# A change to a kernel

A Trainium2 kernel in Tile for eight cores. Each change is traced through the code before it is run; then its result is given, and at the end why.

## The inputs

From the reference program:

~~~python
kernel_name = 'mk_early_fusion_d1_tok_img256_r4_ef3f9c'
~~~

The reference program's inputs, by name, type and shape, before any split over the cores:

~~~text
x: bfloat16 [64, 64, 64, 1]
txt: bfloat16 [64, 32, 64]
L0_tok_p_w: bfloat16 [32, 3]
L0_tok_p_b: bfloat16 [32]
L0_tok_fw: bfloat16 [4, 2, 32, 32, 12, 12, 2]
L0_tok_w1_w: bfloat16 [4, 32, 32]
L0_tok_w1_b: bfloat16 [4, 32]
L0_tok_w2_w: bfloat16 [4, 32, 32]
L0_tok_w2_b: bfloat16 [4, 32]
L0_tok_q1_w: bfloat16 [4, 32]
L0_tok_q1_b: bfloat16 [4]
L0_tok_q2_w: bfloat16 [1, 4]
L0_tok_q2_b: bfloat16 [1]
L0_ffn_Wg: bfloat16 [64, 8]
L0_ffn_bg: bfloat16 [8]
L0_ffn_bias: bfloat16 [8]
L0_ffn_W1: bfloat16 [8, 64, 128]
L0_ffn_b1: bfloat16 [8, 128]
L0_ffn_W2: bfloat16 [8, 128, 64]
L0_ffn_b2: bfloat16 [8, 64]
~~~

## The kernel

This version passes the check below. Parts that the changes do not touch are left out, as marked.

~~~python
import numpy as np
import ml_dtypes
from concourse import mybir, bass
import concourse.tile as tile
BF = mybir.dt.bfloat16
F32 = mybir.dt.float32
F16 = mybir.dt.float16
ACTF = mybir.ActivationFunctionType
ALU = mybir.AluOpType
AX = mybir.AxisListType
SH = ("core_a", "core_b", "hbm")
GROUPS = [list(range(8))]
def input_shard_spec():
    return {"x": (SH, None, None, None), "txt": (SH, None, None)}
def _consts():
    bf = ml_dtypes.bfloat16
    f = {}
    n = np.arange(64)
    kx = np.concatenate([np.arange(12), np.arange(52, 64)])
    ky = np.arange(12)
    phx = 2 * np.pi * np.outer(kx, n) / 64
    phy = 2 * np.pi * np.outer(ky, n) / 64
    cx, sx = np.cos(phx) / 8, np.sin(phx) / 8
    cy, sy = np.cos(phy) / 8, np.sin(phy) / 8
    E = np.zeros((4, 32, 2, 2, 64))
# ... lines 26 to 83 left out
    U = np.zeros((2, 64, 65))
# ... lines 85 to 90 left out
    GX = np.fft.rfft2(np.broadcast_to(lin[:, None], (64, 64)), norm="ortho")
    GY = np.fft.rfft2(np.broadcast_to(lin[None, :], (64, 64)), norm="ortho")
# ... lines 93 to 101 left out
    row = np.tile(lin, 8)
# ... lines 103 to 109 left out
    M = np.zeros((2, 64, 2, 64))
# ... lines 111 to 126 left out
    gyp = np.tile(gy, (4, 1)).astype(np.float32)
    return c16, off16, cb, offb, cg, cs, gyp
def kernel(tc, ins, outs):
# ... lines 130 to 138 left out
    ET = mybir.EngineType
    from contextlib import ExitStack
    with ExitStack() as es:
        cp = es.enter_context(tc.sbuf_pool(name="cp", bufs=1))
        wp = es.enter_context(tc.sbuf_pool(name="wp", bufs=2))
# ... lines 144 to 147 left out
        def G(shape, dt=F32):
            cnt[0] += 1
            return gp.tile(shape, dt, name=f"g{cnt[0]}", tag="g")
        def QB():
            cnt[0] += 1
            return qp.tile([128, 512], F32, name=f"q{cnt[0]}", tag="Q")
        x_sb = cp.tile([128, 4, 64], BF, name="x_sb")
        nc.sync.dma_start(out=x_sb[:], in_=ins["x"].rearrange("(q b) x y o -> (b x) q (y o)", b=2))
        c16 = cp.tile([128, c16_np.shape[1]], F16, name="c16s")
        nc.scalar.dma_start(out=c16[:], in_=c16_d[:, :])
        warm = cp.tile([1, 1], F32, name="warm")
        nc.vector.memset(warm[:], 0.0)
        nc.scalar.activation(warm[:], warm[:], ACTF.Exp)
        cb = cp.tile([128, cb_np.shape[1]], BF, name="cbs")
        cg = cp.tile([5, cg_np.shape[1]], BF, name="cgs")
        cs = cp.tile([32, cs_np.shape[1]], BF, name="css")
        def C16(k):
            o, n = off16[k]
            return c16[:, o:o + n]
        def CB(k):
            o, n = offb[k]
            return cb[:, o:o + n]
        pw = ins["L0_tok_p_w"]
        pw0b = cp.tile([128, 32, 3], BF, name="pw0b")
        nc.sync.dma_start(out=pw0b[:].rearrange("p i c -> p (i c)"),
                          in_=pw.rearrange("i c -> (i c)").unsqueeze(0).to_broadcast([128, 96]))
        prow = cp.tile([5, 32], BF, name="prow")
        for a in range(2):
            nc.gpsimd.dma_start(out=prow[a * 2:a * 2 + 2], in_=pw[:, 1:3].rearrange("i c -> c i"))
        nc.gpsimd.dma_start(out=prow[4:5], in_=ins["L0_tok_p_b"].unsqueeze(0))
        nc.sync.dma_start(out=cg[:], in_=cg_d[:, :])
        fw = ins["L0_tok_fw"]
        wr = []
        def load_fw(l, behind=None):
            raw = wp.tile([128, 32, 72, 2], BF, name="raw", tag="raw")
            if behind is not None:
                nc.vector.tensor_copy(raw[:, 0, 0, :], behind[:, 0, 0:2])
            for h in range(2):
                for mh in range(2):
                    g0 = (h * 2 + mh) * 32
                    nc.sync.dma_start(
                        out=raw[g0:g0 + 32].rearrange("p o m c -> p o (m c)"),
                        in_=fw[l, h, :, :, mh * 6:(mh + 1) * 6].rearrange("i o x y c -> i o (x y c)"),
                    )
            return raw
        def sort_fw(l, raw):
            w = wp.tile([128, 72, 32, 2], BF, name=f"wr{l}", tag="wr")
            src = raw[:].rearrange("p o m c -> p o (m c)").bitcast(F32).rearrange("p o m -> p m o")
            dst = w[:].rearrange("p m o c -> p m (o c)").bitcast(F32)
            if l == 0:
                nc.vector.tensor_copy(dst[:, 0:38], src[:, 0:38])
                nc.scalar.copy(dst[:, 38:61], src[:, 38:61])
                nc.gpsimd.tensor_copy(dst[:, 61:72], src[:, 61:72])
            else:
                for a in range(0, 72, 12):
                    nc.gpsimd.tensor_copy(dst[:, a:a + 12], src[:, a:a + 12])
            wr.append(w)
        raw0 = load_fw(0)
        w1n = cp.tile([32, 4, 32], BF, name="w1n")
        txt_sb = cp.tile([128, 2, 64], BF, name="txt_sb")
        txt_r = ins["txt"].rearrange("b (q s) d -> (b q) (s d)", s=2)
        nc.gpsimd.dma_start(out=txt_sb[:].rearrange("p s d -> p (s d)"), in_=txt_r)
        nc.gpsimd.dma_start(out=w1n[:], in_=ins["L0_tok_w1_w"].rearrange("l o i -> o l i"))
        nc.gpsimd.dma_start(out=cb[:], in_=cb_d[:, :])
        brow = cp.tile([128, 4, 64], BF, name="brow")
        nc.vector.memset(brow[:].rearrange("p l n -> p (l n)").bitcast(F32), 0.0)
        nc.gpsimd.dma_start(out=brow[0:1, :, 0:32], in_=ins["L0_tok_w1_b"].unsqueeze(0))
        w2n = cp.tile([32, 4, 32], BF, name="w2n")
        nc.gpsimd.dma_start(out=w2n[:], in_=ins["L0_tok_w2_w"].rearrange("l o i -> o l i"))
        w2br = cp.tile([1, 4, 32], BF, name="w2br")
        nc.scalar.dma_start(out=w2br[:], in_=ins["L0_tok_w2_b"].unsqueeze(0))
        pcol = cp.tile([32, 8], BF, name="pcol")
        q1T = cp.tile([32, 4], BF, name="q1T")
        nc.scalar.dma_start(out=q1T[:], in_=ins["L0_tok_q1_w"].rearrange("m i -> i m"))
        nc.scalar.dma_start(out=pcol[:, 0:3], in_=pw[:, :])
        nc.scalar.dma_start(out=pcol[:, 3:4], in_=ins["L0_tok_p_b"].unsqueeze(1))
        P_sb, D_sb = [], []
        for h in range(2):
            p_ = cp.tile([128, 2, 3, 8, 32], BF, name=f"P_sb{h}")
            nc.vector.memset(p_[:].rearrange("p u g j k -> p (u g j k)").bitcast(F32), 0.0)
            P_sb.append(p_)
            d = cp.tile([128, 2, 16, 16, 2], BF, name=f"D_sb{h}")
            nc.gpsimd.memset(d[:].rearrange("p c q k o -> p (c q k o)").bitcast(F32), 0.0)
            D_sb.append(d)
        Xbd = [cp.tile([128, 4, 18, 4, 8], BF, name=f"Xbd{h}") for h in range(2)]
        nc.vector.memset(Xbd[0][:].rearrange("p q n g j -> p (q n g j)").bitcast(F32), 0.0)
        nc.gpsimd.memset(Xbd[1][:].rearrange("p q n g j -> p (q n g j)").bitcast(F32), 0.0)
        load = [0.0, 0.0]
        def pick(n):
            a, d = load[0] + 60 + 0.833 * n, load[1] + 75 + 1.04 * n
            if a <= d:
                load[0] = a
                return 0
            load[1] = d
            return 1
        def ev(o, i, n, relu=False):
            if pick(n) == 0:
                if relu:
                    nc.scalar.activation(o, i, ACTF.Relu)
                else:
                    nc.scalar.copy(o, i)
            elif relu:
                nc.vector.tensor_scalar(o, i, 0.0, None, op0=ALU.max)
            else:
                nc.vector.tensor_copy(o, i)
        L0w = cp.tile([128, 24, 32], BF, name="L0w")
        nc.vector.tensor_tensor(
            L0w[:], C16("Y0").unsqueeze(2).to_broadcast([128, 24, 32]),
            pw0b[:, :, 0].unsqueeze(1).to_broadcast([128, 24, 32]), op=ALU.mult)
        t0 = [G([128, 96]) for _ in range(2)]
        for bp in range(4):
            for b2 in range(2):
                for ri in range(2):
                    nc.tensor.matmul(
                        t0[b2][ri * 64:ri * 64 + 64, bp * 24:bp * 24 + 24],
                        x_sb[b2 * 64:b2 * 64 + 64, bp, :],
                        C16("F0")[b2 * 64:b2 * 64 + 64, ri * 24:ri * 24 + 24],
                        start=True, stop=True)
        T0 = cp.tile([128, 24, 4, 2], BF, name="T0")
        for b2 in range(2):
            (nc.scalar.copy if b2 else nc.vector.tensor_copy)(
                T0[:, :, :, b2], t0[b2][:].rearrange("p (q k) -> p k q", k=24))
        X_sb = [[cp.tile([128, 4, 144], BF, name=f"X_sb{i}{h}") for h in range(2)] for i in range(2)]
        hps = [G([128, 288]) for _ in range(4)]
        for q in range(4):
            for g in range(4):
                nc.tensor.matmul(
                    hps[q][g * 32:g * 32 + 32, :], prow[:, :],
                    cg[0:5, (g * 4 + q) * 36:(g * 4 + q) * 36 + 36].unsqueeze(2).to_broadcast([5, 36, 8]),
                    start=True, stop=True, tile_position=(0, g * 32))
        for q in range(4):
            for g3 in range(3):
                for c in range(2):
                    for g in range(4):
# ... lines 282 to 284 left out
                        nc.tensor.matmul(
                            o, L0w[:, ky * 2 + c, :],
                            T0[:, g * 6:g * 6 + 6].rearrange("p k q b -> p k (q b)"),
                            start=False, stop=True, skip_group_check=True)
        def spread(i, h):
            for g in range(4):
                o = Xbd[h][g * 32:g * 32 + 32, :, :, g].rearrange("p q n j -> p (q n) j").bitcast(F32)
                s_ = X_sb[i][h][g * 32:g * 32 + 32].rearrange("p q (n j) -> p (q n) j", j=8).bitcast(F32)
                if g % 2:
                    nc.scalar.copy(o, s_)
                    load[0] += 330
                else:
                    nc.vector.tensor_copy(o, s_)
                    load[1] += 220
        for h in range(2):
# ... lines 300 to 302 left out
            spread(0, h)
        nc.gpsimd.dma_start(out=pcol[:, 4:8], in_=ins["L0_tok_w2_b"].rearrange("l i -> i l"))
        nc.gpsimd.dma_start(out=cs[:], in_=cs_d[:, :])
        q1b = cp.tile([128, 1], BF, name="q1b")
        q2p = cp.tile([128, 1], BF, name="q2p")
        nc.gpsimd.dma_start(out=q1b[:], in_=ins["L0_tok_q1_b"].unsqueeze(1).to_broadcast([4, 32]))
        nc.gpsimd.dma_start(out=q2p[:], in_=ins["L0_tok_q2_w"].rearrange("o m -> m o").to_broadcast([4, 32]))
        q2b = cp.tile([128, 1], BF, name="q2b")
        nc.gpsimd.dma_start(out=q2b[:], in_=ins["L0_tok_q2_b"].unsqueeze(0).to_broadcast([128, 1]))
        gyp = cp.tile([128, 2], F32, name="gyp")
        nc.gpsimd.dma_start(out=gyp[:], in_=gy_d[:, :])
        raws = {}
        def load_after(l):
            raws[l] = load_fw(l, X_sb[0][0])
        w1e = cp.tile([32, 4, 2, 32, 2], BF, name="w1e")
        for t in range(2):
            nc.vector.tensor_copy(w1e[:, :, t], w1n[:].unsqueeze(3).to_broadcast([32, 4, 32, 2]))
        w2e = cp.tile([32, 4, 4, 32], BF, name="w2e")
        V = cp.tile([128, 4, 2, 4, 32], BF, name="V")
        def prep_V():
            vps = G([128, 4, 32])
            for l in range(4):
                nc.tensor.matmul(vps[:, l], w1e[:, l].rearrange("p t o c -> p (t o c)"), CB("I")[0:32, 0:32], start=True, stop=True)
            for l in range(4):
                nc.vector.tensor_tensor(
                    V[:, l].rearrange("p a b o -> p (a b) o"), vps[:, l].unsqueeze(1).to_broadcast([128, 8, 32]),
                    CB("mV").unsqueeze(2).to_broadcast([128, 8, 32]), op=ALU.mult)
        W2T = cp.tile([128, 4, 32], BF, name="W2T")
        lA = []
        A_sb = cp.tile([32, 16], BF, name="A_sb")
        Abc = cp.tile([128, 16, 16], BF, name="Abc")
        Q = [None, None]
        qbias = cp.tile([128, 2], F32, name="qbias")
        q2blk = cp.tile([128, 32], BF, name="q2blk")
        q2pf = cp.tile([128, 2], F32, name="q2pf")
        def prep_w2():
            for l in range(4):
                nc.vector.tensor_copy(w2e[:, l], w2n[:, l].unsqueeze(1).to_broadcast([32, 4, 32]))
            w2ps = G([128, 4, 32])
            for l in range(4):
                nc.tensor.matmul(w2ps[:, l], w2e[:, l].rearrange("p r c -> p (r c)"), CB("I")[0:32, 0:32], start=True, stop=True)
            nc.scalar.copy(W2T[:], w2ps[:])
        def prep_A():
            aps = G([32, 16])
            for l in range(4):
                nc.tensor.matmul(aps[:, l * 4:l * 4 + 4], w2n[:, l], q1T[:], start=True, stop=True)
            nc.vector.tensor_copy(A_sb[:], aps[:])
            abc = G([128, 16, 16])
            for q in range(16):
                nc.tensor.matmul(abc[:, q], cs[:, q * 128:q * 128 + 128], A_sb[:], start=True, stop=True)
            nc.scalar.copy(Abc[:], abc[:])
        def make_lA(l):
            t = cp.tile([128, 16, 4, 32], BF, name=f"lA{l}")
            for q in range(0, 16, 4):
                nc.gpsimd.tensor_tensor(
                    t[:, q:q + 4],
                    Abc[:, q:q + 4, l * 4:l * 4 + 4].unsqueeze(3).to_broadcast([128, 4, 4, 32]),
                    CB("mY").unsqueeze(1).unsqueeze(1).to_broadcast([128, 4, 4, 32]), op=ALU.mult)
            lA.append(t)
        gxl = cp.tile([2, 128], BF, name="gxl")
        lX = cp.tile([64, 2, 4, 32], BF, name="lX")
        xT = cp.tile([64, 512], BF, name="xT")
        def prep_Q():
            q1e = cp.tile([32, 4, 32], BF, name="q1e")
            nc.vector.tensor_copy(q1e[:], q1T[:].unsqueeze(2).to_broadcast([32, 4, 32]))
            pw1d = cp.tile([32, 2], BF, name="pw1d")
            nc.vector.tensor_copy(pw1d[:], pcol[:, 1:2].to_broadcast([32, 2]))
            pw0e = cp.tile([32, 64], BF, name="pw0e")
            nc.vector.tensor_copy(pw0e[:], pcol[:, 0:1].to_broadcast([32, 64]))
            nc.vector.tensor_copy(q2pf[:, 0:1], q2p[:])
            nc.vector.tensor_copy(q2pf[:, 1:2], q2b[:])
            nc.vector.tensor_scalar(q2blk[:], CB("mY"), q2pf[:, 0:1], None, op0=ALU.mult)
            q1ef = q1e[:].rearrange("p m y -> p (m y)")
            xtp = G([64, 512], BF)
            for bp in range(4):
                nc.tensor.transpose(xtp[:, bp * 128:bp * 128 + 128], x_sb[:, bp, :], CB("I"))
            nc.scalar.copy(xT[:], xtp[:])
            sm = G([128, 256])
            nc.tensor.matmul(sm[:, 0:8], q1ef, pcol[:], start=True, stop=True)
            nc.tensor.matmul(sm[0:64, 8:12], pw0e[:], q1T[:], start=True, stop=True)
            nc.tensor.matmul(sm[0:2, 128:256], pw1d[:], q1ef, start=True, stop=True)
            bt = cp.tile([128, 12], F32, name="bt")
# ... lines 385 to 387 left out
            cst = cp.tile([128, 1], F32, name="cst")
            nc.vector.reduce_sum(cst[:], bt[:, 3:8], axis=AX.X)
            for m in range(4):
                nc.vector.tensor_scalar(lX[:, :, m], CB("mX")[0:64].rearrange("p (h y) -> p h y", h=2), bt[0:64, 8 + m:9 + m], None, op0=ALU.mult)
            nc.vector.tensor_tensor(cst[:], cst[:], q1b[:], op=ALU.add)
            nc.vector.tensor_scalar(qbias[:], gyp[:], bt[:, 2:3], cst[:], op0=ALU.mult, op1=ALU.add)
        def init_Q():
            for yh in range(2):
                Q[yh] = QB()
                nc.tensor.matmul(Q[yh][:], gxl[:], cg[0:2, 576:1088], start=True, stop=True, skip_group_check=True)
                nc.tensor.matmul(Q[yh][:], lX[:, yh].rearrange("p m y -> p (m y)"), xT[:], start=False, stop=True, skip_group_check=True)
        NT = 6
        h_all = cp.tile([128, NT, 64], F32, name="h_all")
        f_all = cp.tile([128, NT, 64], F32, name="f_all")
        pwc = cp.tile([128, 8], F32, name="pwc")
        nc.gpsimd.memset(pwc[:], -0.5)
        qT = cp.tile([128, NT, 128], BF, name="qT")
        Vt = {}
        Kt = {}
        def stats(src, n, nm):
            bs = wp.tile([128, n, 6], F32, name=nm + "bs", tag=nm + "bs")
            mv = wp.tile([128, n, 2], F32, name=nm + "mv", tag=nm + "mv")
            for i in range(n):
                nc.vector.bn_stats(bs[:, i], src[:, i])
            for i in range(n):
                nc.vector.bn_aggr(mv[:, i], bs[:, i])
            return mv
        def scale(src, n, nm):
            mv = stats(src, n, nm)
            var = mv[:, :, 1]
            ta = wp.tile([128, n], F32, name=nm + "ta", tag=nm + "ta")
            nc.vector.tensor_scalar(ta[:], var, 1e-5, 1e-24, op0=ALU.add, op1=ALU.mult)
            v64 = wp.tile([128, n], F32, name=nm + "v6", tag=nm + "v6")
            nc.vector.tensor_scalar(v64[:], var, 64.0, None, op0=ALU.mult)
            nc.vector.tensor_tensor(ta[:], v64[:], ta[:], op=ALU.max)
            sc = wp.tile([128, n], F32, name=nm + "sc", tag=nm + "sc")
            nc.gpsimd.tensor_tensor(sc[:], ta[:], pwc[:, 0:n], op=ALU.pow)
            return mv, v64, sc
        def keys(mv, v64, sc, t0_, n, nm, PT):
            mine = cp.tile([128, n, 64], BF, name=nm + "mine")
            mineT = cp.tile([128, n * 64], BF, name=nm + "mineT")
            ht = h_all[:, t0_:t0_ + n]
            f63 = wp.tile([128, n], F32, name=nm + "f63", tag=nm + "f63")
            nc.vector.tensor_tensor(f63[:], ht[:, :, 63], mv[:, :, 0], op=ALU.subtract)
            for i in range(n):
                nc.vector.tensor_scalar(mine[:, i], ht[:, i], mv[:, i, 0:1], sc[:, i:i + 1], op0=ALU.subtract, op1=ALU.mult)
            nc.vector.memset(mine[:, :, 63:64], 1.0)
            kp = PT()
            for i in range(n // 2):
                nc.tensor.matmul(kp[:, i * 128:i * 128 + 128], mine[:, 2 * i:2 * i + 2].rearrange("p a d -> p (a d)"), CB("I"), start=True, stop=True)
            qd = wp.tile([128, n, 64], BF, name=nm + "qd", tag=nm + "qd")
            mx = wp.tile([128, n], F32, name=nm + "mx", tag=nm + "mx")
            nc.vector.tensor_tensor(f63[:], f63[:], sc[:], op=ALU.mult)
            nc.vector.tensor_tensor(mx[:], v64[:], sc[:], op=ALU.mult)
            nc.vector.tensor_tensor(qd[:, :, 0:63], mine[:, :, 0:63], f63[:].unsqueeze(2).to_broadcast([128, n, 63]), op=ALU.subtract)
            nc.vector.scalar_tensor_tensor(qd[:, :, 63], mx[:], -1.0, sc[:], op0=ALU.mult, op1=ALU.mult)
            nc.scalar.copy(mineT[:], kp[:, 0:n * 64])
            ev_v = cp.tile([128, 8, n * 64], BF, name=nm + "evv")
            ev_k = cp.tile([128, 8, n * 64], BF, name=nm + "evk")
# ... lines 447 to 454 left out
            for i in range(n):
                for a in range(2):
                    nc.tensor.matmul(qps[a * 64:a * 64 + 64, i * 128:i * 128 + 128], qd[:, i], CB("I"), start=True, stop=True)
            nc.scalar.copy(qT[:, t0_:t0_ + n].rearrange("p t q -> p (t q)"), qps[:, 0:n * 128])
            s4 = wp.tile([128, n], F32, name=nm + "s4", tag=nm + "s4")
            nc.gpsimd.tensor_scalar(s4[:], sc[:], 4.0, None, op0=ALU.mult)
            for i in range(n):
                nc.gpsimd.tensor_scalar(f_all[:, t0_ + i], ht[:, i], mv[:, i, 0:1], s4[:, i:i + 1], op0=ALU.subtract, op1=ALU.mult)
            for r in range(8):
                for i in range(n // 2):
# ... lines 465 to 468 left out
        S = [{}, {}]
        RS = {}
        def q1_acc(l, q0, n, h=None):
            for q in range(q0, q0 + n):
                for yh in range(2):
                    o = Q[yh][:] if h is None else Q[yh][:, h * 256:h * 256 + 256]
                    i = RS[l][yh * 64:yh * 64 + 64, q]
                    nc.tensor.matmul(
                        o, lA[l][yh * 64:yh * 64 + 64, q].rearrange("p m y -> p (m y)"),
                        i.rearrange("p h n -> p (h n)") if h is None else i[:, h],
                        start=False, stop=True, skip_group_check=True)
        def mix(l, h):
            pp = [G([128, 2, 24, 8]) for _ in range(3)]
# ... lines 482 to 492 left out
        def st1(l, h):
            dps = [G([128, 512]) for _ in range(2)]
            for kk in range(6):
                g3, u = kk // 2, kk % 2
                for c in range(2):
                    nc.tensor.matmul(
# ... lines 499 to 501 left out
                        start=(c == 0), stop=(c == 1))
            nc.tensor.matmul(dps[1][:, 384:448], CB("e0"), brow[:, l], start=True, stop=True)
            for t in range(2):
                nk = 6 + t
# ... lines 506 to 508 left out
        def st2(l, h):
            S[h]["T"] = T_sb = wp.tile([128, 2, 4, 4, 64], BF, name="T_sb", tag="T_sb")
# ... lines 511 to 522 left out
        def st3(l, h, ogp):
            if ogp == 0 and h == 0:
                RS[l] = wp.tile([128, 16, 2, 256], BF, name="r_sb", tag="r_sb")
# ... lines 526 to 534 left out
            for q in range(4):
                ev(r_sb[:, ogp * 8:ogp * 8 + 8, h].rearrange("p (g q) n -> p q g n", q=4)[:, q],
                   rps[q][:].rearrange("p (g n) -> p g n", g=2), 512, relu=True)
        def f1(l, h, bl):
            r_sb = RS[l]
            if bl == 0:
                S[h]["T2"] = wp.tile([128, 2, 24, 32], BF, name="T2", tag="T2")
            for g in range(2):
                t2 = G([128, 24, 16])
                for q in range(8):
                    nc.tensor.matmul(
                        t2[:, :, q * 2:q * 2 + 2], r_sb[:, g * 8 + q, h, bl * 128:bl * 128 + 128],
                        C16("Fy"), start=True, stop=True)
                ev(S[h]["T2"][:, bl, :, g * 16:g * 16 + 16], t2[:], 384)
        def f2(l, h):
            T2 = S[h]["T2"]
            S[h]["R"] = R = wp.tile([128, 24, 3, 2, 4], BF, name="R", tag="R")
# ... lines 552 to 562 left out
        def w2(l, h):
            R = S[h]["R"]
            hps = [G([128, 144]) for _ in range(4)]
            for g in range(4):
                for q in range(4):
                    nc.tensor.matmul(
                        hps[q][g * 32:g * 32 + 32, :], W2T[q * 32:q * 32 + 32, l],
                        R[q * 32:q * 32 + 32, g * 6:g * 6 + 6].rearrange("p k y c b -> p (k y c b)"),
                        start=True, stop=True, tile_position=(q * 32, g * 32))
            nc.tensor.matmul(hps[0][0:32, 0:4], w2br[0:1, l], cg[0:1, 1088:1092], start=False, stop=True,
                             tile_position=(0, 0), skip_group_check=True)
            for q in range(4):
                nc.vector.tensor_tensor(X_sb[(l + 1) % 2][h][:, q], hps[q][:], X_sb[l % 2][h][:, q], op=ALU.add)
                load[1] += 230
            spread((l + 1) % 2, h)
        nc.vector.tensor_copy(h_all[:, 0:2], txt_sb[:])
        kt = scale(h_all, 2, "kt")
        QL = [(l, q) for l in range(3) for q in range(16)]
        def qpairs(n):
            for _ in range(n):
                if QL:
                    q1_acc(*QL.pop(0), 1)
        with tc.manual_schedule(engines={ET.PE, ET.Pool, ET.DVE, ET.Activation}):
# ... lines 586 to 597 left out
            for slot in range(1, 9):
# ... lines 599 to 631 left out
                if slot == 1:
                    init_Q()
                else:
                    qpairs(3)
                if slot == 7:
# ... lines 637 to 645 left out
        W1s = cp.tile([128, 4, 128], BF, name="W1s")
# ... lines 647 to 649 left out
        W2s = cp.tile([128, 8, 64], BF, name="W2s")
        nc.sync.dma_start(out=W2s[:], in_=ins["L0_ffn_W2"].rearrange("e h d -> h e d"))
        b1n = cp.tile([2, 4, 128], BF, name="b1n")
        nc.sync.dma_start(out=b1n[:], in_=ins["L0_ffn_b1"].rearrange("(j a) e -> a j e", a=2))
        w1p = G([128, 512])
        nc.tensor.matmul(w1p[:], CB("M"), W1s[:].rearrange("p j e -> p (j e)"), start=True, stop=False)
        nc.tensor.matmul(w1p[:], CB("Bs")[0:2], b1n[:].rearrange("p j e -> p (j e)"), start=False, stop=True)
        W1f = cp.tile([128, 4, 128], BF, name="W1f")
        nc.scalar.copy(W1f[:].rearrange("p j e -> p (j e)"), w1p[:])
        b2n = cp.tile([8, 64], BF, name="b2n")
        nc.sync.dma_start(out=b2n[:], in_=ins["L0_ffn_b2"])
        Wgs = cp.tile([64, 8], BF, name="Wgs")
        nc.sync.dma_start(out=Wgs[:], in_=ins["L0_ffn_Wg"])
        wgp = G([64, 8])
        nc.tensor.matmul(wgp[:], CB("M")[0:64, 0:64], Wgs[:], start=True, stop=True)
        Wgf = cp.tile([64, 2, 8], BF, name="Wgf")
        nc.vector.tensor_copy(Wgf[:, 0], wgp[:])
        nc.vector.tensor_tensor(Wgf[:, 1], wgp[:], Wgf[:, 0], op=ALU.subtract)
        gb = cp.tile([128, 2, 8], BF, name="gb")
        nc.sync.dma_start(out=gb[:, 0], in_=ins["L0_ffn_bg"].unsqueeze(0).to_broadcast([128, 8]))
        nc.sync.dma_start(out=gb[:, 1], in_=ins["L0_ffn_bias"].unsqueeze(0).to_broadcast([128, 8]))
        gbs = cp.tile([128, 8], F32, name="gbs")
        nc.vector.tensor_tensor(gbs[:], gb[:, 0], gb[:, 1], op=ALU.add)
        zrow = cp.tile([1, 128], BF, name="zrow")
        nc.vector.memset(zrow[:], 0.0)
        es1.close()
        sp = es.enter_context(tc.psum_pool(name="sp", bufs=2))
        ap = es.enter_context(tc.psum_pool(name="ap", bufs=1))
        att = ap.tile([128, 2, 512], F32, name="att")
        ATT = [att[:, 0, 0:256], att[:, 1, 0:256], att[:, 0, 256:512]]
        def scores(blk, prs2):
            s = sp.tile([128, 2, 512], F32, name="s", tag="s")
            for k, (r, p) in enumerate(prs2):
                for a in range(2):
                    nc.tensor.matmul(
                        s[:, a, k * 256:k * 256 + 256], Kt[(r, p)][a * 64:a * 64 + 64, :],
                        qT[a * 64:a * 64 + 64, blk * 2:blk * 2 + 2].rearrange("p t q -> p (t q)"), start=True, stop=True)
            pt = wp.tile([128, 2, 512], BF, name="pt", tag="pt", bufs=4)
            nc.scalar.activation(pt[:], s[:], ACTF.Exp)
            return blk, prs2, pt
        def values(blk, prs2, pt):
            for k, (r, p) in enumerate(prs2):
                for a in range(2):
                    nc.tensor.matmul(ATT[blk][a * 64:a * 64 + 64], Vt[(r, p, a)], pt[:, a, k * 256:k * 256 + 256],
                                     start=False, stop=True, skip_group_check=True)
        TX = [[(2 * i, 0), (2 * i + 1, 0)] for i in range(4)]
        IM = [[(2 * i, p), (2 * i + 1, p)] for p in (1, 2) for i in range(4)]
        def epilogue(blk):
            t0 = blk * 2
            last = blk == 2
            eng = nc.vector if last else nc.gpsimd
            def PT():
                if last:
                    cnt[0] += 1
                    return sp.tile([128, 2, 512], F32, name=f"w{cnt[0]}", tag="s")[:, 0]
                return QB()[:]
            at = wp.tile([128, 256], BF, name="at", tag="at")
            nc.vector.tensor_copy(at[:], ATT[blk])
            yield 1
            un = PT()
            unv = un[:, 0:130].rearrange("p (t d) -> p t d", t=2)
            for i in range(2):
                nc.tensor.matmul(unv[:, i], at[:, i * 128:i * 128 + 128], CB("U"), start=True, stop=True)
            dn1 = wp.tile([128, 2, 1], F32, name="dn1", tag="dn1")
            nc.vector.tensor_copy(dn1[:], unv[:, :, 64:65])
            fc = wp.tile([128, 2, 64], F32, name="fc", tag="fc")
            for i in range(2):
                nc.vector.scalar_tensor_tensor(fc[:, i], f_all[:, t0 + i], dn1[:, i], unv[:, i, 0:64], op0=ALU.mult, op1=ALU.add)
            flo = wp.tile([128, 2], F32, name="flo", tag="flo")
            nc.gpsimd.tensor_scalar(flo[:], dn1[:, :, 0], 5e-12, None, op0=ALU.mult)
            nc.gpsimd.tensor_tensor(flo[:], flo[:], flo[:], op=ALU.mult)
            sq = wp.tile([128, 2, 64], F32, name="sq", tag="sq")
            ss = wp.tile([128, 2], F32, name="ss", tag="ss")
            nc.vector.tensor_tensor(sq[:], fc[:], fc[:], op=ALU.mult)
            nc.vector.reduce_sum(ss[:], sq[:], axis=AX.X)
            nc.vector.tensor_tensor(ss[:], ss[:], flo[:], op=ALU.max)
            rn = wp.tile([128, 2], F32, name="rn", tag="rn")
            nc.gpsimd.tensor_tensor(rn[:], ss[:], pwc[:, 0:2], op=ALU.pow)
            h1 = wp.tile([128, 2, 64], F32, name="h1", tag="h1")
            for i in range(2):
                nc.vector.scalar_tensor_tensor(h1[:, i], fc[:, i], rn[:, i:i + 1], h_all[:, t0 + i], op0=ALU.mult, op1=ALU.add)
            mv = stats(h1, 2, "e")
            vr = wp.tile([128, 2], F32, name="vr", tag="vr")
            eng.tensor_scalar(vr[:], mv[:, :, 1], 1e-5, None, op0=ALU.add)
            rs = wp.tile([128, 2], F32, name="rs", tag="rs")
            nc.gpsimd.tensor_tensor(rs[:], vr[:], pwc[:, 0:2], op=ALU.pow)
            x2 = wp.tile([128, 2, 64], BF, name="x2", tag="x2")
            nc.gpsimd.memset(x2[:, :, 63:64], 1.0)
            for i in range(2):
                eng.tensor_scalar(x2[:, i, 0:63], h1[:, i, 0:63], mv[:, i, 0:1], rs[:, i:i + 1], op0=ALU.subtract, op1=ALU.mult)
            yield 6
            xp = PT()
            for i in range(2):
                for a in range(2):
                    nc.tensor.matmul(xp[a * 64:a * 64 + 64, i * 128:i * 128 + 128], x2[:, i], CB("I"), start=True, stop=True)
            xT2 = wp.tile([128, 256], BF, name="xT2", tag="xT2")
            nc.vector.tensor_copy(xT2[:], xp[:, 0:256])
            yield 1
            lg = PT()
            lgv = lg[:, 0:16].rearrange("p (t e) -> p t e", t=2)
            for i in range(2):
                for k in range(2):
                    nc.tensor.matmul(lgv[:, i], xT2[0:64, i * 128:i * 128 + 128], Wgf[:, k], start=(k == 0), stop=(k == 1))
            ls = wp.tile([128, 2, 8], F32, name="ls", tag="ls")
            nc.vector.tensor_tensor(ls[:], lgv, gbs[:].unsqueeze(1).to_broadcast([128, 2, 8]), op=ALU.add)
            m8 = wp.tile([128, 2, 8], F32, name="m8", tag="m8")
            for i in range(2):
                nc.vector.max(m8[:, i], ls[:, i])
            ex = wp.tile([128, 2, 8], F32, name="ex", tag="ex")
            nc.vector.tensor_tensor(ex[:], ls[:], m8[:, :, 0:1].to_broadcast([128, 2, 8]), op=ALU.subtract)
            mk = wp.tile([128, 2, 8], F32, name="mk", tag="mk")
            nc.vector.tensor_tensor(mk[:], ls[:], m8[:, :, 1:2].to_broadcast([128, 2, 8]), op=ALU.is_ge)
            hh = wp.tile([128, 2, 4, 256], BF, name="hh", tag="hh")
            def experts(jj, hp_, act):
                for j in range(2):
                    for a in range(2):
                        nc.tensor.matmul(hp_[a][:, j * 256:j * 256 + 256], W1f[a * 64:a * 64 + 64, jj * 2 + j],
                                         xT2[a * 64:a * 64 + 64], start=True, stop=True)
                for a in range(2):
                    o, i_ = hh[:, a, jj * 2:jj * 2 + 2].rearrange("p j q -> p (j q)"), hp_[a]
                    if act:
                        nc.scalar.activation(o, i_, ACTF.Relu)
                    else:
                        nc.vector.tensor_scalar(o, i_, 0.0, None, op0=ALU.max)
            def wide():
                cnt[0] += 1
                w = sp.tile([128, 2, 512], F32, name=f"w{cnt[0]}", tag="s")
                return [w[:, 0], w[:, 1]]
            if last:
                experts(0, [QB()[:], QB()[:]], True)
            else:
                experts(0, [QB()[:], QB()[:]], False)
                yield 1
            nc.scalar.activation(ex[:], ex[:], ACTF.Exp)
            nc.vector.tensor_tensor(mk[:], mk[:], ex[:], op=ALU.mult)
            dn = wp.tile([128, 2], F32, name="dn", tag="dn")
            nc.vector.reduce_sum(dn[:], mk[:], axis=AX.X)
            nc.vector.reciprocal(dn[:], dn[:])
            cw = wp.tile([128, 2, 8], BF, name="cw", tag="cw")
            nc.vector.tensor_tensor(cw[:], mk[:], dn[:].unsqueeze(2).to_broadcast([128, 2, 8]), op=ALU.mult)
            experts(1, wide() if last else [QB()[:], QB()[:]], False)
            if not last:
                yield 1
            ct = PT()
            for i in range(2):
                nc.tensor.matmul(ct[0:8, i * 128:i * 128 + 128], cw[:, i], CB("I"), start=True, stop=True)
            cT = wp.tile([8, 256], BF, name="cT", tag="cT")
            (nc.scalar.copy if last else nc.vector.tensor_copy)(cT[:], ct[0:8, 0:256])
            if not last:
                yield 1
            om = cp.tile([128, 2, 64], BF, name=f"om{blk}")
            z = wp.tile([128, 4, 256], BF, name="z", tag="z")
            cs_ = wp.tile([128, 4, 256], BF, name="cs_", tag="cs_")
            for jj in range(2):
                cb_ = QB()
                for j in range(2):
                    nc.tensor.matmul(cb_[:, j * 256:j * 256 + 256], cs[0:8, 2048 + (jj * 2 + j) * 128:2048 + (jj * 2 + j) * 128 + 128], cT[:], start=True, stop=True)
                (nc.scalar.copy if state["end"] else nc.vector.tensor_copy)(cs_[:, jj * 2:jj * 2 + 2].rearrange("p j q -> p (j q)"), cb_[:])
            if not last:
                yield 1
            for jj in range(2):
                yt = PT()
                for j in range(2):
                    for a in range(2):
                        nc.tensor.matmul(yt[a * 64:a * 64 + 64, j * 256:j * 256 + 256], W2s[:, (jj * 2 + j) * 2 + a], hh[:, a, jj * 2 + j], start=True, stop=True)
                nc.vector.tensor_tensor(z[:, jj * 2:jj * 2 + 2].rearrange("p j q -> p (j q)"), yt, cs_[:, jj * 2:jj * 2 + 2].rearrange("p j q -> p (j q)"), op=ALU.mult)
                if not last:
                    yield 1
            yo = QB()
            for i in range(2):
                o = yo[:, i * 64:i * 64 + 64]
                nc.tensor.matmul(o, cT[:, i * 128:i * 128 + 128], b2n[:], start=True, stop=False)
                for j in range(4):
                    nc.tensor.matmul(o, z[:, j, i * 128:i * 128 + 128], CB("I2"), start=False, stop=(j == 3))
            nc.vector.tensor_tensor(om[:].rearrange("p t d -> p (t d)"), yo[:, 0:128], h1[:].rearrange("p t d -> p (t d)"), op=ALU.add)
            ov = nc.dram_tensor(f"ov{blk}", [8, 128, 128], BF)[:, :, :]
            with tc.collective(replica_groups=GROUPS, shared_outs=[ov], sems=1) as cc:
                (recv,) = cc.sems
                k = cc.remote_dma_broadcast_einops(ov, om[:].rearrange("p t d -> p (t d)"), remote_sem=recv, repeat="R p f -> S R p f")
                cc.wait_inc(recv, k, acquire=[ov])
            s0 = 64 if blk == 0 else (blk - 1) * 32
            for r0 in (0, 4):
                eng = nc.scalar if blk == 2 and r0 else nc.sync
                eng.dma_start(out=out[r0 * 8:r0 * 8 + 32, s0:s0 + 32, :].rearrange("n s d -> n (s d)"),
                              in_=ov[r0:r0 + 4].rearrange("r (b q) f -> (r b) (q f)", b=8))
        lag, pend = [], []
        state = {"end": False}
        def run(blk, prs2):
            lag.append(scores(blk, prs2))
            if len(lag) > 2:
                values(*lag.pop(0))
            for g in list(pend):
                g[1] -= 1
                if g[1] <= 0:
                    g[1] = next(g[0], None)
                    if g[1] is None:
                        pend.remove(g)
        def flush():
            while lag:
                values(*lag.pop(0))
        with tc.manual_schedule(engines={ET.PE, ET.Activation}):
            for b in range(2):
                nc.tensor.matmul(att[:, b], zrow[:], cg[0:1, 0:512], start=True, stop=True, skip_group_check=True)
            Qr = cp.tile([128, 2, 512], BF, name="Qr")
            for kk in range(2):
                qi = [Q[yh][:].rearrange("p (b x) -> p b x", b=8)[:, :, kk * 32:kk * 32 + 32].rearrange(
                    "p b (q k) -> p b q k", k=2) for yh in range(2)]
                qo = [Qr[:, yh, kk * 256:kk * 256 + 256].rearrange("p (k b q) -> p b q k", k=2, b=8) for yh in range(2)]
                nc.scalar.activation(qo[0], qi[0], ACTF.Relu, bias=qbias[:, 0:1])
                nc.vector.tensor_scalar(qo[1], qi[1], qbias[:, 1:2], 0.0, op0=ALU.add, op1=ALU.max)
            run(0, TX[0])
            run(0, TX[1])
            hp = QB()
            hpv = hp[:, 0:256].rearrange("p (k h y) -> p k h y", k=4, h=2)
            for k in range(4):
                for yh in range(2):
                    nc.tensor.matmul(hpv[:, k, yh], Qr[:, yh, k * 128:k * 128 + 128], q2blk[:], start=True, stop=True)
            nc.vector.tensor_scalar(h_all[:, 2:6].rearrange("p k d -> p (k d)"), hp[:, 0:256], q2pf[:, 1:2], None, op0=ALU.add)
            ki = scale(h_all[:, 2:6], 4, "ki")
            run(0, TX[2])
            run(0, TX[3])
            keys(*ki, 2, 4, "ki", QB)
            for blk, prs, end in ((1, TX[:2], 0), (0, IM, 1), (1, TX[2:] + IM, 1), (2, TX + IM, 1)):
                for pr in prs:
                    run(blk, pr)
                if end:
                    if blk == 2:
                        flush()
                        state["end"] = True
                    pend.append([epilogue(blk), 2])
            while pend:
                for g in pend[::-1]:
                    if next(g[0], None) is None:
                        pend.remove(g)
~~~

## The check

Each version is built for the chip and then run in the instruction-level simulator with its race detector on. The run must end, and the outputs must be finite and agree with the reference within bounds. A version can fail by a data race, a semaphore race, a deadlock, NaN or inf, wrong values, a read of memory that it has not written, or a refusal by the build. The simulator fills memory that was never written with NaN and refuses most reads of bytes that still belong to an earlier tile. Tile gives a tile its slot at its first write; tiles of one tag take their slots in the order in which the code first writes them, while other ready work may be reordered; a deadlock over slots is found when the kernel is built. The race detector takes semaphore waits and drains, with what follows from them, as order. Queue order serves between TensorE's matmuls and transposes, except in the row-tile case below; on another engine it does not order a compute instruction's write after an earlier compute instruction's read, whatever the distance. It also counts as data races, when nothing orders them, two engines on one PSUM bank and 32-partition quadrant, reads included; two matmuls from different row tiles of one tiling mode into one bank and quadrant; and two Pool instructions in which different Q7 cores both read or both write the same 16 partitions, the cores being counted from each operand's start partition. A wait on an engine's compute instruction covers its earlier compute instructions. Most reads of SBUF or PSUM bytes last written under another tensor's name are refused, padding included.

## Change 1, to the kernel above

~~~diff
--- before.py
+++ after.py
@@ -705,23 +705,24 @@
                 return QB()[:]
             at = wp.tile([128, 256], BF, name="at", tag="at")
             nc.vector.tensor_copy(at[:], ATT[blk])
-            yield 1
+            if not last:
+                yield 1
             un = PT()
             unv = un[:, 0:130].rearrange("p (t d) -> p t d", t=2)
             for i in range(2):
                 nc.tensor.matmul(unv[:, i], at[:, i * 128:i * 128 + 128], CB("U"), start=True, stop=True)
+            fc = wp.tile([128, 2, 64], F32, name="fc", tag="fc")
+            for i in range(2):
+                nc.vector.scalar_tensor_tensor(fc[:, i], f_all[:, t0 + i], unv[:, i, 64:65], unv[:, i, 0:64], op0=ALU.mult, op1=ALU.add)
             dn1 = wp.tile([128, 2, 1], F32, name="dn1", tag="dn1")
             nc.vector.tensor_copy(dn1[:], unv[:, :, 64:65])
-            fc = wp.tile([128, 2, 64], F32, name="fc", tag="fc")
-            for i in range(2):
-                nc.vector.scalar_tensor_tensor(fc[:, i], f_all[:, t0 + i], dn1[:, i], unv[:, i, 0:64], op0=ALU.mult, op1=ALU.add)
             flo = wp.tile([128, 2], F32, name="flo", tag="flo")
             nc.gpsimd.tensor_scalar(flo[:], dn1[:, :, 0], 5e-12, None, op0=ALU.mult)
             nc.gpsimd.tensor_tensor(flo[:], flo[:], flo[:], op=ALU.mult)
             sq = wp.tile([128, 2, 64], F32, name="sq", tag="sq")
             ss = wp.tile([128, 2], F32, name="ss", tag="ss")
-            nc.vector.tensor_tensor(sq[:], fc[:], fc[:], op=ALU.mult)
-            nc.vector.reduce_sum(ss[:], sq[:], axis=AX.X)
+            for i in range(2):
+                nc.vector.tensor_tensor_reduce(sq[:, i], fc[:, i], fc[:, i], 1.0, 0.0, ALU.mult, ALU.add, ss[:, i:i + 1])
             nc.vector.tensor_tensor(ss[:], ss[:], flo[:], op=ALU.max)
             rn = wp.tile([128, 2], F32, name="rn", tag="rn")
             nc.gpsimd.tensor_tensor(rn[:], ss[:], pwc[:, 0:2], op=ALU.pow)
@@ -729,22 +730,21 @@
             for i in range(2):
                 nc.vector.scalar_tensor_tensor(h1[:, i], fc[:, i], rn[:, i:i + 1], h_all[:, t0 + i], op0=ALU.mult, op1=ALU.add)
             mv = stats(h1, 2, "e")
-            vr = wp.tile([128, 2], F32, name="vr", tag="vr")
-            eng.tensor_scalar(vr[:], mv[:, :, 1], 1e-5, None, op0=ALU.add)
             rs = wp.tile([128, 2], F32, name="rs", tag="rs")
-            nc.gpsimd.tensor_tensor(rs[:], vr[:], pwc[:, 0:2], op=ALU.pow)
+            nc.gpsimd.tensor_scalar(rs[:], mv[:, :, 1], 1e-5, -0.5, op0=ALU.add, op1=ALU.pow)
             x2 = wp.tile([128, 2, 64], BF, name="x2", tag="x2")
             nc.gpsimd.memset(x2[:, :, 63:64], 1.0)
             for i in range(2):
                 eng.tensor_scalar(x2[:, i, 0:63], h1[:, i, 0:63], mv[:, i, 0:1], rs[:, i:i + 1], op0=ALU.subtract, op1=ALU.mult)
-            yield 6
+            yield 7
             xp = PT()
             for i in range(2):
                 for a in range(2):
                     nc.tensor.matmul(xp[a * 64:a * 64 + 64, i * 128:i * 128 + 128], x2[:, i], CB("I"), start=True, stop=True)
             xT2 = wp.tile([128, 256], BF, name="xT2", tag="xT2")
             nc.vector.tensor_copy(xT2[:], xp[:, 0:256])
-            yield 1
+            if not last:
+                yield 2
             lg = PT()
             lgv = lg[:, 0:16].rearrange("p (t e) -> p t e", t=2)
             for i in range(2):
@@ -760,43 +760,52 @@
             mk = wp.tile([128, 2, 8], F32, name="mk", tag="mk")
             nc.vector.tensor_tensor(mk[:], ls[:], m8[:, :, 1:2].to_broadcast([128, 2, 8]), op=ALU.is_ge)
             hh = wp.tile([128, 2, 4, 256], BF, name="hh", tag="hh")
-            def experts(jj, hp_, act):
+            def up(jj, hp_):
                 for j in range(2):
                     for a in range(2):
                         nc.tensor.matmul(hp_[a][:, j * 256:j * 256 + 256], W1f[a * 64:a * 64 + 64, jj * 2 + j],
                                          xT2[a * 64:a * 64 + 64], start=True, stop=True)
+                return hp_
+            def relu(jj, hp_, acts):
                 for a in range(2):
                     o, i_ = hh[:, a, jj * 2:jj * 2 + 2].rearrange("p j q -> p (j q)"), hp_[a]
-                    if act:
+                    if acts[a]:
                         nc.scalar.activation(o, i_, ACTF.Relu)
                     else:
                         nc.vector.tensor_scalar(o, i_, 0.0, None, op0=ALU.max)
+            def banks(n=2):
+                return [QB()[:] for _ in range(n)]
             def wide():
                 cnt[0] += 1
                 w = sp.tile([128, 2, 512], F32, name=f"w{cnt[0]}", tag="s")
                 return [w[:, 0], w[:, 1]]
+            def gate():
+                nc.scalar.activation(ex[:], ex[:], ACTF.Exp)
+                nc.vector.tensor_tensor(mk[:], mk[:], ex[:], op=ALU.mult)
+                dn = wp.tile([128, 2], F32, name="dn", tag="dn")
+                nc.vector.reduce_sum(dn[:], mk[:], axis=AX.X)
+                nc.vector.reciprocal(dn[:], dn[:])
+                cw = wp.tile([128, 2, 8], BF, name="cw", tag="cw")
+                nc.vector.tensor_tensor(cw[:], mk[:], dn[:].unsqueeze(2).to_broadcast([128, 2, 8]), op=ALU.mult)
+                return cw
             if last:
-                experts(0, [QB()[:], QB()[:]], True)
+                h0, h1_ = up(0, banks()), up(1, wide())
+                cw = gate()
+                relu(0, h0, [1, 1])
+                relu(1, h1_, [0, 0])
             else:
-                experts(0, [QB()[:], QB()[:]], False)
-                yield 1
-            nc.scalar.activation(ex[:], ex[:], ACTF.Exp)
-            nc.vector.tensor_tensor(mk[:], mk[:], ex[:], op=ALU.mult)
-            dn = wp.tile([128, 2], F32, name="dn", tag="dn")
-            nc.vector.reduce_sum(dn[:], mk[:], axis=AX.X)
-            nc.vector.reciprocal(dn[:], dn[:])
-            cw = wp.tile([128, 2, 8], BF, name="cw", tag="cw")
-            nc.vector.tensor_tensor(cw[:], mk[:], dn[:].unsqueeze(2).to_broadcast([128, 2, 8]), op=ALU.mult)
-            experts(1, wide() if last else [QB()[:], QB()[:]], False)
-            if not last:
-                yield 1
+                relu(0, up(0, banks()), [state["end"]] * 2)
+                yield 2
+                cw = gate()
+                relu(1, up(1, banks()), [state["end"]] * 2)
+                yield 2
             ct = PT()
             for i in range(2):
                 nc.tensor.matmul(ct[0:8, i * 128:i * 128 + 128], cw[:, i], CB("I"), start=True, stop=True)
             cT = wp.tile([8, 256], BF, name="cT", tag="cT")
-            (nc.scalar.copy if last else nc.vector.tensor_copy)(cT[:], ct[0:8, 0:256])
+            (nc.scalar.copy if state["end"] else nc.vector.tensor_copy)(cT[:], ct[0:8, 0:256])
             if not last:
-                yield 1
+                yield 2
             om = cp.tile([128, 2, 64], BF, name=f"om{blk}")
             z = wp.tile([128, 4, 256], BF, name="z", tag="z")
             cs_ = wp.tile([128, 4, 256], BF, name="cs_", tag="cs_")
@@ -806,7 +815,7 @@
                     nc.tensor.matmul(cb_[:, j * 256:j * 256 + 256], cs[0:8, 2048 + (jj * 2 + j) * 128:2048 + (jj * 2 + j) * 128 + 128], cT[:], start=True, stop=True)
                 (nc.scalar.copy if state["end"] else nc.vector.tensor_copy)(cs_[:, jj * 2:jj * 2 + 2].rearrange("p j q -> p (j q)"), cb_[:])
             if not last:
-                yield 1
+                yield 2
             for jj in range(2):
                 yt = PT()
                 for j in range(2):
@@ -877,7 +886,14 @@
                         flush()
                         state["end"] = True
                     pend.append([epilogue(blk), 2])
-            while pend:
-                for g in pend[::-1]:
-                    if next(g[0], None) is None:
-                        pend.remove(g)
+            one_, two = pend[-2:] if len(pend) > 1 else (None, pend[-1])
+            next(two[0])
+            for g in pend[:-1]:
+                for _ in g[0]:
+                    pass
+            for _ in range(2):
+                w = sp.tile([128, 2, 512], F32, name="wf", tag="s")
+                for k in range(4):
+                    nc.tensor.matmul(w[:, k % 2], CB("I"), Qr[:, k % 2], start=True, stop=True)
+            for _ in two[0]:
+                pass
~~~

### Trace

1. Hunks in order.
 - Epilogue head: `yield 1` only if not last. `fc` (tag "fc") now takes its scalar from PSUM `unv[:, i, 64:65]`. `dn1` is copied after it. `sq`/`ss` come from two `tensor_tensor_reduce` calls.
 - `vr` is removed. `rs` comes from one Pool `tensor_scalar` with add and pow. `yield 6` becomes 7, and the yield after `xT2` becomes 2 for non-last only.
 - `experts` is split into `up` and `relu`; `banks` and `gate` are new. PSUM tags "Q" and "s" are used. ACT takes some ReLUs and the `cT` copy when `state["end"]`.
 - Later yields go from 1 to 2, except the one in the `yt` loop.
 - Tail: `next(two[0])`, exhaust the others, two "wf" tiles of tag "s" with four matmuls each, then exhaust `two`.

2. The PSUM scalar. The instruction has in0 `f_all` in SBUF, in1 `unv[:, i, 0:64]` in PSUM, and the scalar `unv[:, i, 64:65]` in PSUM. Does that make two PSUM inputs? The Trainium skill's PSUM page allows one tensor input from PSUM and says pointer scalars do not count. The scalar is [128,1] fp32 at element offset 64 or 129 of the bank, which is 4-byte aligned. CB("U") gives 65 columns per `unv[:, i]`, so column 64 is written by the matmul. Legal, and the values equal the old `dn1`.

3. Bank conflict in that read: could the `fc` of i=0 run while the matmul of i=1 writes the same bank? Both matmuls are traced before the first `fc`, and Tile serializes same-bank pairs of two engines within a tensor. The `fc` therefore waits for both. `dn1` is then copied on the same engine, DVE. `flo` on Pool reads `dn1` in SBUF, not PSUM.

4. `nc.vector.tensor_tensor_reduce(sq[:, i], fc[:, i], fc[:, i], 1.0, 0.0, ALU.mult, ALU.add, ss[:, i:i + 1])`. The operands are SBUF fp32 starting at partition 0, so no quadrants differ. Read as out, in0, in1, scale, initial scalar, op0, op1, accumulator, it gives the sum of fc squared from 0, the old `ss`. Both columns of `ss` are written before the max: i=0 writes column 0, i=1 column 1. The positional order of the arguments is not shown by any other line; the Trainium skill does not say. This stays as a small refusal risk.

5. `nc.gpsimd.tensor_scalar(rs[:], mv[:, :, 1], 1e-5, -0.5, op0=ALU.add, op1=ALU.pow)`. Pool already runs `ALU.pow` in `tensor_tensor` with `pwc` holding -0.5, and two-operation `tensor_scalar` with other ops in `keys`' `f_all`. (var+1e-5)^-0.5 is the same value, with a positive base. `mv` is SBUF, written by `bn_aggr`. All Pool operands start at partition 0, so each core keeps its own 16 partitions. No later line reads `vr`.

6. Generator timing by hand. Epilogue 0 is appended with count 2, before 10 runs of block 1 and 12 of block 2. Segments fire at run 2 (yield 1), 3 (yield 7), 10 (2), 12 (2), 14 (2), 16 (2), 18 (2), 20 (1), 21 (1) and 22, where it ends. So it ends exactly at the last run, before `flush()`. Epilogue 1 has 12 runs: 2, 3 (yield 7), 10 (2), 12 (`lg`, `relu(0)`, yield 2). It remains, and `pend` is [ep1, ep2]. The unpack `one_, two` gets two items; `one_` is unused.

7. Is `at` of block 1 still complete when read? After each run `lag` holds two entries. At block 2's run 1 the next-to-last pair of block 1 is accumulated, and at run 2 the last one, before the `pend` loop. For block 2, `flush()` precedes the append. Each `at` therefore follows its values.

8. Slots of `wp` tags, bufs 2. `next(two[0])` traces ep2's `at`, `fc`, `h1`, `x2`, `rs` while ep1's `h1` lives until its `om`. Ep0 finished at run 22, so ep2's `h1` takes ep0's slot, whose accessors are all earlier in the code. `hh`, `ex`, `mk`, `cT`, `z`, `cs_` of ep2 are first written after ep1 is exhausted. `xT2` likewise.

9. Tag "Q". The pool's bufs line is left out; `QB` tiles are used at most two unread at once, which the old `experts` also required. In segment 4 the order is `lg`, bank, bank: the second bank needs `lg`'s slot, whose only reader `ls` is traced before. Ep1 after the end: bank, bank, read by ACT `relu(1, ...)`, then `ct`, `cb_`, `cb_`, `yt`, `yt`, `yo`, each with its reader before the second next. In ep2, `up(0, banks())` holds two and `relu(0, h0, [1, 1])` frees them before `cb_` asks. No cycle.

10. Tag "s", two slots. Order at the end: the last two `scores` tiles, ep2's `un`, wf, wf, `xp`, `lg`, wide, `ct`, `yt`, `yt`. `un` needs a score slot, freed by an Exp earlier on ACT. The first wf needs the other score slot; the second wf needs `un`'s, freed by `fc` and `dn1` on DVE, which depend on nothing later. `xp` and `lg` take the wf slots, freed by TensorE alone. wide needs `xp` read by the `xT2` copy; `ct` needs `lg` read by `ls`; the first `yt` can take the slot of `ct`, freed by the `cT` copy, or that of wide, freed by `relu(1, h1_, [0, 0])`. In PE order `ct` comes after `up(1, ...)`, and nothing `relu` needs lies behind `ct`. Closed.

11. The wf matmuls: `CB("I")` is [128,128] bf16, `Qr[:, k % 2]` [128,512] bf16, output [128,512] fp32, one bank. `Qr` halves are fully written in the two `kk` trips (256 columns each). k=0 and 2 write bank half 0 twice, both with start=True, full array, no second row tile. Nothing reads w, so its values do not matter, and the next tiles write before they read: `xp` columns 0:256 are written and 0:256 read; `lg` 0:16; `ct[0:8, 0:256]`.

12. ACT and PE follow code order under `manual_schedule`. Does any ACT instruction wait on PE work behind something that waits on it? For ep2: PE runs up 0, up 1, then `ct`; ACT runs gate Exp, two ReLUs, then the `cT` copy. Exp needs `ex` from DVE, which needs `lg`, earlier on PE. `gate` is called before `relu(0)` but frees no bank that PE wants sooner. No cycle. In ep1, gate's Exp precedes `up(1)` and needs only `ls`.

13. Names: `h1_` does not overwrite `h1`, which `om` reads. `gate` only reads `ex` and `mk` as closures and returns `cw` on both branches. The broadcasts run ep0, ep1, ep2 with their own `ov{blk}` and semaphore, the same order on every core. Previously ep2 could precede ep1 at the tail; the `out` slices are disjoint.

14. Nothing found breaks. The riskiest new access is the DVE read of the denominator straight from PSUM, closed by the pointer-scalar exception and by both `CB("U")` matmuls being traced first. The slot question is closed by epilogue 0 ending at run 22. What is left is a refusal over `tensor_tensor_reduce` or the Pool pow with an immediate. The forecast is a pass.

Verdict before the run: it passes the check (chance of passing: 80 in 100).

### Result

The version was refused by the build.

~~~text
AssertionError: tensor_scalar on nc.gpsimd: op0=add and op1=pow must each be one of bypass, add, subtract, mult, max, min, is_equal, is_gt, is_ge, is_le, is_lt, the Pool engine's TENSOR_SCALAR op set (neuron-cc: NCC_IXCG966 "Instruction engine check failed (Pool)"; a bit-vector op pair is a Vector-engine-only form there, NCC_IBIR766). not_equal and the bit-vector ops run on nc.vector.tensor_scalar; divide, pow, mod and abs_max on neither engine's tensor_scalar
~~~

## Trying a fix

Steps 5 and 14 weighed this instruction: 14 left "the Pool pow with an immediate" open as a refusal risk, and 5 argued from `tensor_tensor` with `ALU.pow`, a different op set. The message names op0=add, op1=pow on nc.gpsimd, which is the new `rs` line. The old `vr` add and `tensor_tensor` pow must return.

~~~diff
--- before.py
+++ after.py
@@ -732,5 +732,7 @@
             mv = stats(h1, 2, "e")
             rs = wp.tile([128, 2], F32, name="rs", tag="rs")
-            nc.gpsimd.tensor_scalar(rs[:], mv[:, :, 1], 1e-5, -0.5, op0=ALU.add, op1=ALU.pow)
+            vr = wp.tile([128, 2], F32, name="vr", tag="vr")
+            eng.tensor_scalar(vr[:], mv[:, :, 1], 1e-5, None, op0=ALU.add)
+            nc.gpsimd.tensor_tensor(rs[:], vr[:], pwc[:, 0:2], op=ALU.pow)
             x2 = wp.tile([128, 2, 64], BF, name="x2", tag="x2")
             nc.gpsimd.memset(x2[:, :, 63:64], 1.0)
~~~

The add goes through `tensor_scalar` and the pow through the Pool `tensor_tensor`, both forms that the passing kernel built. `vr` takes back 8 bytes per partition in each of two slots, as before, and its reader follows at once, so no slot cycle arises. A second fault may have been hidden: the build stopped at epilogue 0, after its `tensor_tensor_reduce` calls had been accepted, but before the two "wf" tiles, whose values nothing reads, and the new tail order over tags "s" and "Q". Chance of passing: 72 in 100.

The patched version passed the check.

The run confirms that splitting add and pow clears the refusal, with the rest of change 1 in place; the patched version was not run on a chip. The patch cures the fault and gives up only the fused `rs` instruction. "must return" is too strong: only pow has to leave `tensor_scalar`; the add could stand on either engine. In a slot, `vr`'s 8 bytes are padded to 32 per partition.

## Why change 1 failed

The build's own message gives the rule: the op set belongs to the instruction and the engine together, and pow lies outside that of `tensor_scalar` on Pool and on Vector alike, so moving the fused line to `nc.vector` would not build either. Before the change the add alone used `tensor_scalar`, and pow stood in a Pool `tensor_tensor` against `pwc`, which holds -0.5.

On a chip. The build refuses this version, so no program exists and nothing reaches a chip.

The trace in hindsight. Step 5 quoted the right line and took its two-operation form from `keys`' `f_all`. That line uses subtract and mult, both in the allowed set, so it says nothing of pow.

The printed code held a hint. Every pow in the printed lines of the passing kernel is a Pool `tensor_tensor` against `pwc`, a whole tile filled by `nc.gpsimd.memset(pwc[:], -0.5)`, though a `tensor_scalar` immediate would have needed no such tile. That is a hint of the limit, not a statement of it.

Step 14 did name the risk, but still forecast a pass. Step 4's doubt about the argument order of `tensor_tensor_reduce` did not come true: the patched version keeps both calls and passes.

To carry over. When a change puts an op into a `tensor_scalar`, alone or fused with another, check each op against the set which that instruction takes on that engine; pow accepted in a Pool `tensor_tensor` does not make it legal in `tensor_scalar`.
